# A change to a kernel

A Trainium2 kernel in raw Bass. Each change is traced through the code before it is run; then its result is given, and at the end why.

## The inputs

From the reference program:

~~~python
kernel_name = 'mk_gps_d2_gnn_r64_6ef481'
~~~

The reference program's inputs, by name, type and shape:

~~~text
x: float32 [128, 512]
src: int32 [2048]
dst: int32 [2048]
edge_weight: float32 [2048]
L0_gnn_W_gcn: float32 [2, 512, 512]
L0_gnn_b_gcn: float32 [2, 512]
L0_gnn_W_mlp: float32 [2, 512, 512]
L0_gnn_b_mlp: float32 [2, 512]
L0_mix_Wq: float32 [512, 512]
L0_mix_Wkv: float32 [1024, 512]
L0_ffn_Wg: float32 [512, 8]
L0_ffn_W1: float32 [8, 512, 1024]
L0_ffn_b1: float32 [8, 1024]
L0_ffn_W2: float32 [8, 1024, 512]
L0_ffn_b2: float32 [8, 512]
L1_gnn_W: float32 [512, 512]
L1_gnn_b: float32 [512]
L1_gnn_diffusion_weights: float32 [4]
L1_mix_W_qkv: float32 [512, 1536]
L1_mix_W_out: float32 [512, 512]
L1_mix_b_out: float32 [512]
L1_ffn_gate_w: float32 [512, 16]
L1_ffn_routing_bias: float32 [16]
L1_ffn_w1: float32 [16, 512, 1365]
L1_ffn_w2: float32 [16, 512, 1365]
L1_ffn_w3: float32 [16, 1365, 512]
L1_ffn_sw1: float32 [512, 1365]
L1_ffn_sw2: float32 [512, 1365]
L1_ffn_sw3: float32 [1365, 512]
~~~

## The kernel

This version passes the check below. Parts that the changes do not touch are left out, as marked.

~~~python
import numpy as np
import concourse.bass as bass
from concourse import mybir
ALU = mybir.AluOpType
ACT = mybir.ActivationFunctionType
AX_X = mybir.AxisListType.X
F32 = mybir.dt.float32
F32R = mybir.dt.float32r
I32 = mybir.dt.int32
P = 128
D = 512
KT = D // P
EDGES = 2048
ET = EDGES // P
EQ = 4
HEADS = 8
DH = D // HEADS
PAIRS = HEADS // 2
PW = 2 * (DH + 1)
# ... lines 20 to 22 left out
EG = P // TOP0
GROUPS = E0 // EG
CHUNKS0 = F0 // D
E1 = 16
K1 = 4
F1 = 1365
NE = E1 + 1
CHUNK = [(0, 512), (512, 512), (1024, F1 - 1024)]
NC = len(CHUNK)
FT = -(-F1 // P)
LAST_ROWS = F1 - (FT - 1) * P
# ... lines 34 to 40 stand in the diff
S_OWN = CW // P
S_TAIL = CW - S_OWN * P
S_TILES = S_OWN + 1
assert S_TAIL <= FEW and HALVES * S_OWN + 1 == FT
S_CHUNK = [(0, 512), (512, CW - 512)]
# ... lines 46 to 55 stand in the diff
FULL = [m for m in range(NE) if KINDS[m] == "D"]
SPARSE = [m for m in range(NE) if KINDS[m] == "S"]
assert len(KINDS) == NE and len(FULL) == 1 + BUSY and len(SPARSE) == E1 - BUSY
COUNTED, PLACED, POSITIONED, TURNED, GATED = range(1, 6)
CHOSEN, ORDERED, POSITIONS, PLAIN, PLAIN_T = range(1, 6)
FIRST_GATHER, REST_GATHER = 1, 2
SPREADS = [(0, 4), (4, 4), (8, E1 - BUSY - 8)]
# ... lines 63 to 68 left out
SLOT = 3 * D
# ... lines 70 to 72 left out
TINY = 1e-37
LAST_EXPERTS = [slice(0, EG // 2), slice(EG // 2, EG)]
HALF = [slice(0, D // 2), slice(D // 2, D)]
HALF_T = [slice(0, KT // 2), slice(KT // 2, KT)]
FIRST = [(0, slice(0, 1)), (0, slice(1, 2)), (1, slice(2, 4))]
def even(n):
    return n + n % 2
# ... lines 80 to 86 stand in the diff
    size_w = KT * D * 4
    size_pair = 2 * SLOT * 4
    def slot_at(i):
        return base + size_set * i
    def place(name, shape, dt, at):
        return nc.alloc_sbuf_tensor_at(name, shape, dt, offset=at)
    class Cursor:
        def __init__(self, at):
            self.at = at
        def __call__(self, name, shape, dt=F32):
            t = place(name, shape, dt, self.at)
            self.at += up32(int(np.prod(shape[1:])) * 4)
            return t
    w_set = [place(f"w_set{i}", [P, KT, EG, D], F32, slot_at(i)) for i in range(SLOTS)]
# ... lines 101 to 115 left out
    wk1_sb = c("wk1_sb", [P, KT, D])
    wq1_sb = c("wq1_sb", [P, KT, D])
    wv1_sb = c("wv1_sb", [P, KT, D])
    gnn_w_sb = c("gnn_w_sb", [P, KT, D])
    wout_sb = c("wout_sb", [P, KT, 2 + D])
    wout_sum = wout_sb[:, :, 1:2]
    at_tail = c.at
# ... lines 123 to 137 stand in the diff
    hots = c("hots", [P, len(SPARSE), FEW])
    gates = c("gates", [P, len(SPARSE), FEW])
    hS = c("hS", [P, S_TILES, P])
    hTS = c("hTS", [P, S_TILES, P])
    y_sb = c("y_sb", [P, D])
    order_row = c("order_row", [E1, E1])
    order_col = c("order_col", [E1, 1])
# ... lines 145 to 154 left out
    assert c.at <= at_tail
    c = Cursor(pair_at[1] + size_pair)
# ... lines 157 to 159 left out
    assert c.at <= slot_at(3)
# ... lines 161 to 163 left out
    at_x2 = d.at
# ... lines 165 to 168 left out
    at_xT = d.at
# ... lines 170 to 174 left out
    xsT = place("xsT", [P, KT, P], F32, at_xT)
    ident = d("ident", [P, P])
# ... lines 177 to 186 left out
    def part(i):
# ... lines 188 to 220 left out
    act_a = d("act_a", [P, F1])
# ... lines 222 to 236 left out
    gnn_b_row = place("gnn_b_row", [1, D], F32, e.at)
# ... lines 238 to 251 left out
    assert max(d.at, e.at, f.at) <= nc.sbuf_usable_end, (d.at, e.at)
    ps = nc.alloc_psum_tensor("ps", [P, 8, 512], F32)
    def bank(i):
        return ps[:, i, :]
    def tiles(i):
        return ps[:, i, :].rearrange("p (t n) -> p t n", t=KT)
    def row_of(i):
        return ps[:, i:i + NC, :].rearrange("p b n -> p (b n)")[:, 0:F1]
    def half_tiles(i, b):
        return ps[:, i + b, HALF[0]].rearrange("p (t n) -> p t n", t=KT // 2)
    def half_bank(i):
        return ps[:, i, HALF[0]]
    x2_ps = [half_bank(4), half_bank(7)]
    unit_1_ps = [half_bank(2), half_bank(3)]
    wout_halves = [ps[:, 2, 0:1 + D // 2], half_bank(6)]
    x_parts, x3_parts = ([tiles(i)[:, 0:n] for i, n in zip(banks, (1, 1, 2))] for banks in ((0, 2, 6), (3, 5, 4)))
    mix_halves = [ps[:, i, HALF[0]].rearrange("p (t n) -> p t n", t=KT // 2) for i in (0, 7)]
    mean2_ps = ps[:, 5, 0:2]
    plan = Cursor(0)
    def plan_cols(n):
        plan.at += n
        return slice(plan.at - n, plan.at)
    gate1_out = bank(7)[:, plan_cols(E1)]
    counts_row, counts_col = bank(7)[0:E1, plan_cols(E1)], bank(7)[0:E1, plan_cols(2)][:, 0:1]
    chosenT_ps, beforeT_ps, plainT_ps = (bank(7)[0:E1, plan_cols(P)] for _ in range(3))
# ... lines 277 to 279 left out
    assert plan.at <= 512
    def both_halves(i):
        return ps[:, i:i + 2, HALF[0]].rearrange("p b (t n) -> p b t n", t=KT // 2)
    last_halves = [half_bank(7), half_bank(6)]
    sum_halves = [half_bank(0), half_bank(1)]
    first_gathered = bank(6)[:, 0:KT * FEW]
# ... lines 286 to 292 stand in the diff
        return nc.alloc_semaphore(name)
    ld_x, ld_small, ld_rows = sem("ld_x"), sem("ld_small"), sem("ld_rows")
    ld_k, ld_q, ld_v, ld_gnn_w, ld_wout = sem("ld_k"), sem("ld_q"), sem("ld_v"), sem("ld_gnn_w"), sem("ld_wout")
    ld_gcn = [sem(f"ld_gcn{i}") for i in range(2)]
    ld_mlp = [sem(f"ld_mlp{i}") for i in range(2)]
    ld_b, ld_l1_rows = sem("ld_b"), sem("ld_l1_rows")
    ld_set = [[sem(f"ld_set{i}_{t}") for t in range(KT)] for i in range(SLOTS)]
# ... lines 300 to 305 stand in the diff
    var_ready, rstd_ready = sem("var_ready"), sem("rstd_ready")
    deg_ready, dinv_ready = sem("deg_ready"), sem("dinv_ready")
    xn_ready, xnT_ps, xnT_ready = sem("xn_ready"), sem("xnT_ps"), sem("xnT_ready")
    hot_ready, hot_used = sem("hot_ready"), sem("hot_used")
    adj1_ready, adjT_ps, adjT_ready = sem("adj1_ready"), sem("adjT_ps"), sem("adjT_ready")
    y_ps, y_ready = sem("y_ps"), sem("y_ready")
# ... lines 312 to 332 left out
    hi_ready, lo_ready, used, pads = sem("hi_ready"), sem("lo_ready"), sem("used"), sem("pads")
    act_ready, h_ready = sem("act_ready"), sem("h_ready")
    raw_used, hTS_ready, y_few_ready, added = (sem(n) for n in ("raw_used", "hTS_ready", "y_few_ready", "added"))
    plan_ready, plan_ps, table_ready = (sem(n) for n in ("plan_ready", "plan_ps", "table_ready"))
    rows_ready, hots_ready, gates_ready, round_ps, round_ready = (sem(n) for n in ("rows_ready", "hots_ready", "gates_ready", "round_ps", "round_ready"))
    hT_ps, hT_hi_ready, hT_lo_ready = sem("hT_ps"), sem("hT_hi_ready"), sem("hT_lo_ready")
    last_ps, sum_ps, out_ready, out_stored = sem("last_ps"), sem("sum_ps"), sem("out_ready"), sem("out_stored")
# ... lines 340 to 350 left out
    unit_of, few_of = {}, {}
    for m in range(NE + 1):
        for part, e, n in ((0, m, KT), (2, m - 1, W3_UNITS), (1, m, KT)):
# ... lines 354 to 367 left out
    def turned(m):
        return sum(len(HT_CHUNK) if is_full(i) else len(S_HT) for i in range(m))
    def full_no(m):
        return FULL.index(m)
    def few_no(m):
        return SPARSE.index(m)
    def own_rows(g):
        return slice(FEW * g, FEW * g + FEW)
    def quarter(g):
        return slice(LEAST * g, LEAST * g + LEAST)
    block = nc.Block()
    with block as blk:
        @blk.sync
        def _(sp):
            sp.dma_start(x0[:], x).then_inc(ld_x, 16)
            sp.dma_start(wk0_sb[:], wk0).then_inc(ld_k, 16)
            sp.dma_start(wq0_sb[:], wq0).then_inc(ld_q, 16)
            sp.dma_start(gcn0_sb[:], gcn_w[0]).then_inc(ld_gcn[0], 16)
            sp.dma_start(wv0_sb[:], wv0).then_inc(ld_v, 16)
            sp.dma_start(mlp0_sb[:], mlp_w[0]).then_inc(ld_mlp[0], 16)
            sp.dma_start(gcn1_sb[:], gcn_w[1]).then_inc(ld_gcn[1], 16)
            sp.dma_start(mlp1_sb[:], mlp_w[1]).then_inc(ld_mlp[1], 16)
            def load_set(g, r, w, t):
                slot = set_no(g, r, w) % SLOTS
                source = (w1_0, w2_0)[w]
                if set_no(g, r, w) == SETS - 1 and t == KT - 1:
                    for own, landed in zip(LAST_EXPERTS, (ld_set[slot][t], ld_last_experts)):
                        sp.dma_start(w_set[slot][:, t, own], source[g, r, :, t, own]).then_inc(landed, 16)
                    return
                sp.dma_start(w_set[slot][:, t], source[g, r, :, t]).then_inc(ld_set[slot][t], 16)
            for r in range(CHUNKS0):
                for t in range(KT):
                    load_set(0, r, 0, t)
                if r == 0:
                    sp.wait_ge(hot_used, ET // EQ)
            for t in range(KT):
                load_set(0, 0, 1, t)
            sp.wait_ge(k_ps, 1)
            load_set(0, 1, 1, 0)
            sp.wait_ge(q_ps, 1)
            load_set(0, 1, 1, 1)
            sp.wait_ge(y_ps, 1)
            load_set(0, 1, 1, 2)
            sp.wait_ge(v_ps, 1)
            load_set(0, 1, 1, 3)
            sp.wait_ge(mlp_ps, 1)
            load_set(1, 0, 0, 0)
            sp.wait_ge(gcn_ps, 2)
            load_set(1, 0, 0, 1)
            sp.wait_ge(mlp_ps, 2)
            load_set(1, 0, 0, 2)
            load_set(1, 0, 0, 3)
            for g, r, w in ((1, 1, 0), (1, 0, 1), (1, 1, 1)):
                for t in range(KT):
                    sp.wait_ge(ffn_used, used_of(set_no(g, r, w) - SLOTS, t))
                    load_set(g, r, w, t)
            def load_up(raw, landed, w, j):
                ks = slice(ROWS * j, ROWS * j + ROWS)
                sp.dma_start(raw[:, ks], w[:, ks]).then_inc(landed[j], 16)
            for t, (to, w, landed) in enumerate(((wk1_sb, wk1, ld_k), (wq1_sb, wq1, ld_q), (wv1_sb, wv1, ld_v))):
                sp.wait_ge(ffn_used, used_of(set_no(0, 1, 1), t))
                sp.dma_start(to[:], w).then_inc(landed, 16)
            sp.wait_ge(ffn_used, used_of(set_no(1, 1, 0), KT - 1))
            load_up(w1_all, ld_up[0], sw1, 0)
            sp.dma_start(gnn_w_sb[:], gnn_w).then_inc(ld_gnn_w, 16)
            sp.dma_start(wout_sb[:, :, 2:2 + D], wout).then_inc(ld_wout, 16)
            def load_down(w, u):
                t0, n = DOWN[u]
                sp.dma_start(w3_raw[:, t0:t0 + n], w[:, t0:t0 + n]).then_inc(ld_down[u], 16)
            def one(w, i):
                return w[bass.ds(i, 1)].rearrange("a p t n -> (a p) t n")
            def wait_unused(m, part, k):
                if is_full(m):
                    sp.wait_ge(lo_ready, unit_of[m, part, k] + 1)
                else:
                    sp.wait_ge(raw_used, few_of[m, part, k] + 1)
            def next_up(m, part, w):
                for j in range(KT // ROWS):
                    wait_unused(m - 1, part, ROWS * j + ROWS - 1)
                    load_up((w1_all, w2_all)[part], ld_up[part], w, j)
            def next_down(m, e):
                w = one(w3, e + 1) if is_full(m) else one(w3s, e)
                for u in range(W3_UNITS):
                    wait_unused(m - 1, 2, u)
                    load_down(w, u)
            sp.wait_ge(unit_ps, 2)
            sp.dma_start(bout_all[:], row(bout).to_broadcast([P, D])).then_inc(ld_l1_rows, 16)
            load_up(w1_all, ld_up[0], sw1, 1)
            for j in range(KT // ROWS):
                load_up(w2_all, ld_up[1], sw2, j)
            for u in range(W3_UNITS):
                load_down(w3[0], u)
            sp.wait_ge(table_ready, 1)
            expert_now, expert_then = None, None
            for m in range(1, NE):
                at = FULL.index(m) - 1 if is_full(m) else BUSY + SPARSE.index(m)
                expert_now = sp.value_load(table[0:1, at:at + 1], min_val=0, max_val=E1 - 1)
                next_up(m, 0, one(w1, expert_now))
                if m > 1:
# ... lines 467 to 478 stand in the diff
            sp.wait_ge(out_stored, 32)
        @blk.gpsimd
        def _(pool):
            pg = nc.gpsimd
            n = [0]
            def then(ins):
# ... lines 485 to 489 left out
            then(pg.memset(ident[:], 0.0))
            pg.affine_select(out=ident[:], in_=ident[:], compare_op=ALU.not_equal, fill=1.0, base=0,
# ... lines 492 to 528 left out
        def _(act):
# ... lines 530 to 535 left out
            def copy_xnT(l, i):
                act.wait_ge(xnT_ps, l + 1)
                a.copy(xnT[:], tiles(i)).then_inc(xnT_ready, 1)
# ... lines 539 to 544 left out
            def copy_v(l):
                act.wait_ge(v_ps, l + 1)
                v_in = bank(4).rearrange("p (h v) -> p h v", h=HEADS)
                if l == 0:
                    a.copy(v_aug[:, :, 0:DH], v_in).then_inc(v_ready, 1)
# ... lines 550 to 552 left out
            def copy_ah(i):
                act.wait_ge(ah_ps, i + 1)
                a.copy(ahT[:], tiles(1)).then_inc(ah_ready, 1)
# ... lines 556 to 560 left out
            a.copy(y[:], bank(1)).then_inc(y_ready, 1)
# ... lines 562 to 569 left out
            act.dma_start(gnn_b_row[:], row(gnn_b)).then_inc(ld_gnn_b, 16)
# ... lines 571 to 586 left out
            for i, (_, ts) in enumerate(FIRST):
                act.wait_ge(xnT_ps, 3 + i)
                a.copy(xnT[:, ts], x_parts[i]).then_inc(xnT_ready, 1)
            act.wait_ge(var_ready, 3)
            for b in range(2):
                a.copy(x2[:, HALF[b]], x2_ps[b]).then_inc(x2_ready, 1)
            def hi_up(g, raw, landed, e):
                act.wait_ge(landed, 16 * (e + 1))
                if g >= PAIRS_N:
                    act.wait_ge(used, g - PAIRS_N + 1)
                a.copy(s_hi[pair_of(g)][:, 0:F1], raw[:, 0:F1]).then_inc(hi_ready, 1)
# ... lines 598 to 601 left out
            def hi_w3(e, u):
                t0, n = DOWN[u]
                g = unit_w3(e, u)
                act.wait_ge(ld_down[u], 16 * (e + 1))
                act.wait_ge(used, g - PAIRS_N + 1)
                a.copy(s_hi[pair_of(g)][:, 0:n * D], w3_raw[:, t0:t0 + n].rearrange("p t n -> p (t n)")).then_inc(hi_ready, 1)
            def silu(e):
                act.wait_ge(used, unit_w1(e, KT - 1) + 1)
                if e > 0:
                    act.wait_ge(h_ready, e)
                else:
                    act.wait_ge(rstd_ready, 4)
                a.activation(act_a[:], row_of(0), ACT.Silu, scale=rstd[:]).then_inc(act_ready, 1)
            def silu_few(e):
                act.wait_ge(raw_used, few_of[e, 0, KT - 1] + 1)
                act.wait_ge(h_ready, e)
                a.activation(act_a[:, 0:CW], few_row(0), ACT.Silu).then_inc(act_ready, 1)
            def hT_to_hi(e, c):
                act.wait_ge(hT_ps, turned(e) + c + 1)
                t0, n = HT_CHUNK[c]
                a.copy(hT_hi[:, t0:t0 + n], tiles(NC + c)[:, 0:n]).then_inc(hT_hi_ready, 1)
            def copy_hTS(e, c):
                act.wait_ge(hT_ps, turned(e) + c + 1)
                t0, n = S_HT[c]
                a.copy(hTS[:, t0:t0 + n], tiles(NC + c)[:, 0:n]).then_inc(hTS_ready, 1)
            def copy_first_gather():
                act.wait_ge(round_ps, FIRST_GATHER)
                a.copy(exS[:, :, 0:FEW], first_gathered.rearrange("p (t n) -> p t n", t=KT)).then_inc(round_ready, 1)
            def copy_gathered(k):
                act.wait_ge(round_ps, REST_GATHER + k)
                a.copy(exS[:, k, FEW:FEW * len(SPARSE)], rounds[k]).then_inc(round_ready, 1)
            def copy_spread(b):
                act.wait_ge(round_ps, REST_GATHER + KT + b)
                q0, n = SPREADS[b]
                a.copy(spread[:, q0:q0 + n], rounds[KT + b].rearrange("p (t n) -> p t n", t=KT)[:, 0:n]).then_inc(round_ready, 1)
# ... lines 637 to 641 left out
            a.copy(zT[:], tiles(0)).then_inc(zT_ready, 1)
# ... lines 643 to 648 left out
            for b in range(2):
                act.wait_ge(mixT_ps, 1 + b)
                a.copy(mixT[:, HALF_T[b]], mix_halves[b]).then_inc(mixT_ready, 1)
# ... lines 652 to 657 left out
            for i, (_, ts) in enumerate(FIRST):
                act.wait_ge(xnT_ps, 6 + i)
                a.copy(xT_hi[:, ts], x3_parts[i]).then_inc(x_hi_ready, 1)
# ... lines 661 to 682 left out
            for chunk in range(NC):
# ... lines 684 to 698 left out
            for m in range(2, NE):
# ... lines 700 to 708 left out
                    hi_w2(m, 3)
                elif is_full(m - 1):
                    end_full(m - 1)
                    silu_few(m)
                else:
                    copy_hTS(m - 1, 0)
# ... lines 715 to 724 stand in the diff
            n_seq = [0]
            def then(ins):
                n_seq[0] += 1
                ins.then_inc(seq, 1)
                dve.wait_ge(seq, n_seq[0])
            def variance(x_in):
# ... lines 731 to 733 left out
            def normalise(l, x_in):
                dve.wait_ge(rstd_ready, l + 1)
                v.tensor_scalar(xn[:], x_in, mean_var[:, 0:1], rstd[:], ALU.subtract, ALU.mult).then_inc(xn_ready, 1)
# ... lines 737 to 746 left out
            def scale_xT():
                dve.wait_ge(scale_ps, 1)
                dve.wait_ge(xnT_ready, 5)
                v.tensor_tensor(xsT[:], xnT[:], bank(2)[:, 0:P].unsqueeze(1).to_broadcast([P, KT, P]),
                                ALU.mult).then_inc(xsT_ready, 1)
            def scaled_keys():
                dve.wait_ge(k_ps, 2)
                v.tensor_scalar(neg_k[:], bank(3), rstd[:], 0.0, ALU.mult, ALU.min).then_inc(negk_ready, 1)
                then(v.tensor_scalar(k_phi[:], bank(3), rstd[:], 0.0, ALU.mult, ALU.max))
# ... lines 756 to 758 left out
            def negative(ready, i, neg, done):
                dve.wait_ge(*ready)
                v.tensor_scalar(neg[:], bank(i), 0.0, None, ALU.min).then_inc(done, 1)
            def phi(z, ready, i, neg, done):
                dve.wait_ge(*ready)
                v.scalar_tensor_tensor(z, bank(i), 0.0, neg[:], ALU.max, ALU.add).then_inc(done, 1)
# ... lines 765 to 772 left out
            def keep_diagonal(l):
                dve.wait_ge(kv_ps, l + 1)
                kv = ps[:, 5:7, 0:2 * PW].rearrange("p b (i c) -> p b i c", i=2)
                own = kv_diag[:].rearrange("p (b i) c -> p b i c", i=2)
                for half in range(2):
                    rows, cols = slice(DH * half, DH * half + DH), slice(PW // 2 * half, PW // 2 * half + PW // 2)
                    last = v.tensor_copy(own[rows, :, :, cols], kv[rows, :, :, cols])
                last.then_inc(kv_ready, 1)
            def attended(l):
# ... lines 782 to 786 left out
                v.tensor_tensor(mix[:].rearrange("p (b h c) -> p b h c", b=2, c=DH), o[:, :, :, 0:DH],
                                r.unsqueeze(3).to_broadcast([P, 2, HEADS // 2, DH]), ALU.mult).then_inc(mix_ready, 1)
            def attended_half(b):
# ... lines 790 to 794 left out
                v.tensor_tensor(mix[:, HALF[b]].rearrange("p (h c) -> p h c", c=DH), o[:, :, 0:DH],
                                r.unsqueeze(2).to_broadcast([P, HEADS // 2, DH]), ALU.mult).then_inc(mix_ready, 1)
# ... lines 797 to 811 left out
            def lo_w3(e, u):
                t0, tiles_n = DOWN[u]
# ... lines 814 to 832 left out
            cols = iota[:].unsqueeze(1).to_broadcast([P, EQ, P])
            for q in range(ET // EQ):
# ... lines 835 to 842 left out
                v.tensor_tensor(hot[:, :, 1], hot[:, :, 2].bitcast(F32), of_edge(ew_lo), ALU.mult).then_inc(hot_ready, 1)
# ... lines 844 to 852 left out
            v.tensor_scalar(adj1[:], adj1[:], deg[:, 2:3], None, ALU.mult).then_inc(adj1_ready, 1)
# ... lines 854 to 871 left out
            v.tensor_scalar(poly_a[:, 0], cnt[:, 1], small[:, 5:6], None, ALU.mult).then_inc(poly_ready, 1)
# ... lines 873 to 880 left out
            v.scalar_tensor_tensor(polyT[:], poly_bank(3), diff_w[:, 3:4], polyT[:], ALU.mult, ALU.add).then_inc(poly_ready, 1)
# ... lines 882 to 890 left out
            v.tensor_scalar(small[:, 0:1], small[:, 2:3], -1.0, None, ALU.mult).then_inc(max0_ready, 1)
            dve.wait_ge(exp0_ready, 1)
            then(v.reciprocal(small[:, 3:4], small[:, 1:2]))
            v.tensor_scalar(probs0[:], probs0[:], small[:, 3:4], None, ALU.mult).then_inc(probs_ready, 1)
            dve.wait_ge(probs_bc, 1)
            def choose(g):
                every = bank(5 + g).rearrange("p (e m) -> p e m", m=P)
                own = probs0[:, EG * g:EG * g + EG]
# ... lines 899 to 906 left out
                v.tensor_tensor(hot_gate[g][:], hot_tok[g][:], own.unsqueeze(2).to_broadcast([P, EG, TOP0]),
                                ALU.mult).then_inc(hot_gate_ready, 1)
            def copy_exT(g):
                dve.wait_ge(gather_ps, g + 1)
                v.tensor_copy(exT[g][:], tiles(1)).then_inc(exT_ready, 1)
# ... lines 912 to 914 left out
            def copy_midT(g, r):
                dve.wait_ge(midT_ps, CHUNKS0 * g + r + 1)
                v.tensor_copy(midT[r][:], tiles(0)).then_inc(midT_ready, 1)
# ... lines 918 to 933 left out
            for b, ts in FIRST:
                dve.wait_ge(ffn0_ps, b + 1)
                cols = slice(P * ts.start, P * ts.stop)
                own = slice(P * (ts.start - KT // 2 * b), P * (ts.stop - KT // 2 * b))
                v.tensor_scalar(xn[:, cols], x2_ps[b][:, own], mean2, None, ALU.subtract).then_inc(xn_ready, 1)
# ... lines 939 to 941 left out
            v.tensor_scalar(scaled_polyT, polyT[:], rstd[:], None, ALU.mult).then_inc(scaled_poly_ready, 1)
# ... lines 943 to 972 left out
            def gated(e):
                dve.wait_ge(act_ready, e + 1)
                dve.wait_ge(used, unit_w2(e, KT - 1) + 1)
                if e > 0:
                    dve.wait_ge(hT_ps, turned(e))
                gate = scaled_gate[:, full_no(e) - 1:full_no(e)] if e > 0 else weights1[:, 0:1]
                v.scalar_tensor_tensor(h[:, 0:F1], act_a[:], gate, row_of(NC), ALU.mult, ALU.mult).then_inc(h_ready, 1)
            def gated_tails():
                for g in range(HALVES):
                    own = own_rows(g)
# ... lines 983 to 985 left out
            def gated_few(e):
                dve.wait_ge(act_ready, e + 1)
                dve.wait_ge(raw_used, few_of[e, 1, KT - 1] + 1)
                dve.wait_ge(hT_ps, turned(e))
                rows = hS[:].rearrange("p t n -> p (t n)")
                v.tensor_tensor(rows[:, 0:S_OWN * P], act_a[:, 0:S_OWN * P], few_row(NC)[:, 0:S_OWN * P], ALU.mult)
                gated_tails().then_inc(h_ready, 1)
            def copy_y(e):
                dve.wait_ge(raw_used, few_of[e, 2, W3_UNITS - 1] + 1)
                if few_no(e) > 0:
                    dve.wait_ge(added, few_no(e))
                v.tensor_copy(y_sb[:], bank(7)).then_inc(y_few_ready, 1)
            def hT_to_lo(e, c):
                dve.wait_ge(hT_hi_ready, NC * full_no(e) + c + 1)
                t0, n = HT_CHUNK[c]
                v.tensor_tensor(hT_lo[:, t0:t0 + n], tiles(NC + c)[:, 0:n], hT_hi[:, t0:t0 + n].bitcast(F32),
                                ALU.subtract).then_inc(hT_lo_ready, 1)
            def router_max():
# ... lines 1004 to 1007 left out
                v.tensor_scalar(small[:, 0:1], small[:, 2:3], -1.0, None, ALU.mult).then_inc(negmax1_ready, 1)
            def choose():
                other = logits1[:].unsqueeze(1).to_broadcast([P, E1, E1])
                own = logits1[:].unsqueeze(2).to_broadcast([P, E1, E1])
# ... lines 1012 to 1016 left out
            def plan_order():
# ... lines 1018 to 1024 left out
                v.scalar_tensor_tensor(positionT[:], beforeT_ps, 1.0, chosenT[:], ALU.add, ALU.mult).then_inc(plan_ready, 1)
# ... lines 1026 to 1032 left out
            def routed_gates():
# ... lines 1034 to 1039 left out
                v.tensor_scalar(plain[:], w, small[:, 7:8], None, ALU.mult).then_inc(plan_ready, 1)
# ... lines 1041 to 1043 left out
            def plan_gates():
# ... lines 1045 to 1048 left out
                v.tensor_tensor(gates[:], hots[:], gate_at[:, BUSY:E1].unsqueeze(2).to_broadcast(each), ALU.mult).then_inc(gates_ready, 1)
# ... lines 1050 to 1058 left out
            v.memset(hS[:, S_OWN], 0.0)
# ... lines 1060 to 1078 left out
            for m in range(2, NE):
# ... lines 1080 to 1088 left out
                    lo_w2(m, 2)
                    lo_w2(m, 3)
                elif is_full(m - 1):
                    end_full(m - 1)
                else:
                    gated_few(m - 1)
                    copy_y(m - 1)
# ... lines 1096 to 1106 stand in the diff
                    dve.wait_ge(added, few_no(last))
                v.tensor_copy(y_sb[:, HALF[b]], last_halves[b]).then_inc(y_few_ready, 1)
            dve.wait_ge(x3_ready, 1)
            for b in range(2):
                dve.wait_ge(sum_ps, b + 1)
                v.tensor_tensor(xn[:, HALF[b]], sum_halves[b], x3[:, HALF[b]], ALU.add).then_inc(out_ready, 1)
        @blk.tensor
        def _(pe):
            t_ = nc.tensor
            mm = t_.matmul
            def transpose_x(l, i):
                pe.wait_ge(xn_ready, l + 1)
                for k in range(KT):
                    last = t_.transpose(tiles(i)[:, k], xn[:, P * k:P * k + P], ident[:])
                last.then_inc(xnT_ps, 1)
            def transpose_parts(rows_ready, rows, to):
                for i, (_, ts) in enumerate(FIRST):
                    pe.wait_ge(xn_ready, rows_ready[i])
                    for t in range(ts.start, ts.stop):
                        last = t_.transpose(to[i][:, t - ts.start], rows[:, P * t:P * t + P], ident[:])
                    last.then_inc(xnT_ps, 1)
            def project_q(w, rows, ms=range(KT)):
                for m in ms:
                    for k in range(KT):
                        last = mm(tiles(2)[:, m], w[:, k, P * m:P * m + P], rows[:, k], start=(k == 0), stop=(k == KT - 1))
                if KT - 1 in ms:
                    last.then_inc(q_ps, 1)
            def project_kv(i, done, w, ks=range(KT)):
                for k in ks:
                    last = mm(bank(i), xnT[:, k], w[:, k], start=(k == 0), stop=(k == KT - 1))
                if KT - 1 in ks:
                    last.then_inc(done, 1)
            def keys_values(l):
                pe.wait_ge(kphi_ready, l + 1)
                pe.wait_ge(v_ready, l + 1)
                for p in range(PAIRS):
                    last = mm(ps[:, 5 + p // 2, PW * (p % 2):PW * (p % 2) + PW], k_phi[:, P * p:P * p + P],
                              v_aug[:, 2 * p:2 * p + 2].rearrange("p h c -> p (h c)"), start=True, stop=True)
                last.then_inc(kv_ps, 1)
            def attend(l):
                pe.wait_ge(kv_ready, l + 1)
                pe.wait_ge(qphi_ready, l + 1)
                for p in range(PAIRS):
                    last = mm(ps[:, 3 + p // 2, PW * (p % 2):PW * (p % 2) + PW], q_phi[:, p], kv_diag[:, p], start=True, stop=True)
# ... lines 1151 to 1153 left out
            def neighbours(rows, i, done, adj=adjT):
                for k in range(KT):
                    last = mm(tiles(i)[:, k], rows[:, P * k:P * k + P], adj[:], start=True, stop=True)
                last.then_inc(done, 1)
# ... lines 1158 to 1197 left out
            def keep_warm_briefly(steps, i):
                for _ in range(steps):
                    mm(tiles(i)[:, 0], ident[:], ones[:], start=True, stop=True)
# ... lines 1201 to 1221 left out
            t_.transpose(bank(5)[:, P:2 * P], cnt[:, 0], ident[:]).then_inc(adjT_ps, 1)
# ... lines 1223 to 1263 left out
            def transpose_gate(g):
                pe.wait_ge(hot_gate_ready, g + 1)
                pe.wait_ge(exT_ready, g + 1)
                t_.transpose(bank(1)[:, 0:P], hot_gate[g][:].rearrange("p j t -> p (j t)"), ident[:]).then_inc(gateT_ps, 1)
            def ffn_up(g, r, t):
                n = set_no(g, r, 0)
                pe.wait_ge(ld_set[n % SLOTS][t], loads_of(n))
                for j in range(EG):
                    own = slice(TOP0 * j, TOP0 * j + TOP0)
                    last = mm(bank(3 + CHUNKS0 * g + r)[own], exT[g][:, t, own], w_set[n % SLOTS][:, t, j], start=False, stop=True,
                              skip_group_check=True)
# ... lines 1275 to 1282 left out
            def ffn_down(g, r, t):
                n = set_no(g, r, 1)
                pe.wait_ge(ld_set[n % SLOTS][t], loads_of(n))
                for j in range(EG):
                    own = slice(TOP0 * j, TOP0 * j + TOP0)
                    last = mm(bank(2)[own], midT[r][:, t, own], w_set[n % SLOTS][:, t, j], start=False, stop=True,
                              skip_group_check=True)
                last.then_inc(ffn_used, 1)
            def ffn_down_halves(r, t):
# ... lines 1292 to 1294 left out
                def experts(b, js):
                    for j in js:
                        own = slice(TOP0 * j, TOP0 * j + TOP0)
                        last = mm(unit_1_ps[b][own], midT[r][:, t, own], w_set[n % SLOTS][:, t, j, HALF[b]], start=False, stop=True,
                                  skip_group_check=True)
# ... lines 1300 to 1316 left out
            def mean_of_x1_and_first():
                mm(mean2_ps, ident[:], sums_first, start=True, stop=True)
                mm(mean2_ps[:, 0:1], scatter[0][:], unit_sum[:, 0:1], start=False, stop=True, skip_group_check=True)
            def scatter_last(b):
                mm(x2_ps[b], scatter[1][:], unit_out[:, HALF[b]], start=False, stop=True, skip_group_check=True).then_inc(ffn0_ps, 1)
            def mean_of_last():
                mm(mean2_ps, scatter[1][:], unit_sum[:, 1:3], start=False, stop=True, skip_group_check=True).then_inc(mean2_ps_ready, 1)
            pe.wait_ge(probs_ready, 1)
            for e in range(E0):
                last = t_.transpose(ps[:, 5 + e // KT, P * (e % KT):P * (e % KT) + P],
                                    probs0[:, e:e + 1].to_broadcast([P, P]), ident[:])
# ... lines 1328 to 1359 left out
            pe.wait_ge(midT_ready, 3)
            for t in range(KT):
                ffn_down_halves(0, t)
            transpose_mid(1, 1)
            pe.wait_ge(poly_sums_ready, 1)
            pe.wait_ge(ld_gnn_b, 16)
# ... lines 1366 to 1371 stand in the diff
            pe.wait_ge(unit_ready, 3)
            mean_of_last()
            scatter_last(1)
            transpose_parts((3, 4, 5), xn, x_parts)
            pe.wait_ge(ld_k, 32)
            for i, (_, ts) in enumerate(FIRST):
# ... lines 1378 to 1380 left out
            t_.transpose(bank(2)[:, 0:P], rstd[:].to_broadcast([P, P]), ident[:]).then_inc(scale_ps, 1)
# ... lines 1382 to 1391 left out
            def diffused(ks, cols=slice(0, D)):
                for k in ks:
                    last = mm(bank(1)[:, cols], zT[:, k], gnn_w_sb[:, k, cols], start=False, stop=(k == KT - 1 and cols == HALF[1]))
# ... lines 1395 to 1399 left out
            diffused(range(3, KT), HALF[0])
            def transpose_mix(b):
                pe.wait_ge(mix_ready, 2 + b)
                for k in range(KT // 2):
                    at = P * (KT // 2 * b + k)
                    last = t_.transpose(mix_halves[b][:, k], mix[:, at:at + P], ident[:])
                last.then_inc(mixT_ps, 1)
            def project_out(b, ks):
                cols = (slice(1, 2 + D // 2), slice(2 + D // 2, 2 + D))[b]
                for k in ks:
                    last = mm(wout_halves[b], mixT[:, k], wout_sb[:, k, cols], start=(k == 0), stop=(k == KT - 1))
# ... lines 1411 to 1413 left out
            diffused(range(3, KT), HALF[1]).then_inc(gnn1_ps, 1)
# ... lines 1415 to 1432 left out
            def up_with_lo(g, i, k):
# ... lines 1434 to 1437 left out
                last.then_inc(used, 1)
# ... lines 1439 to 1441 left out
            def up_few(e, part, k):
                pe.wait_ge(ld_up[part][k // ROWS], 16 * (e + 1))
                w = (w1_raw, w2_raw)[part][k]
                tokens = slice(FEW * few_no(e), FEW * few_no(e) + FEW)
                for c0, n in S_CHUNK:
                    for g in range(HALVES):
                        last = mm(bank(NC * part + c0 // D)[FEW * g:FEW * g + FEW, 0:n], exS[:, k, tokens],
                                  w[:, CW * g + c0:CW * g + c0 + n], start=(k == 0), stop=(k == KT - 1), skip_group_check=True)
                last.then_inc(raw_used, 1)
            def up_least(e, part, k):
# ... lines 1452 to 1460 stand in the diff
                    pe.wait_ge(hT_lo_ready, NC * full_no(m) + NC)
                else:
                    pe.wait_ge(hTS_ready, len(S_HT) * few_no(m) + len(S_HT))
            def up_part(m, part, k):
                if k == 0 and m > 0:
                    if part == 0:
                        pe.wait_ge(act_ready, m)
                    else:
                        h_taken(m - 1)
                if is_full(m):
                    up(unit_of[m, part, k], NC * part, k)
                elif m == NE - 1:
                    up_least(m, part, k)
                else:
                    up_few(m, part, k)
            def transpose_h(e, c):
                pe.wait_ge(h_ready, e + 1)
                if is_full(e):
                    t0, n = HT_CHUNK[c]
                    for t in range(n):
                        last = t_.transpose(tiles(NC + c)[:, t], h[:, P * (t0 + t):P * (t0 + t) + P], ident[:])
                else:
                    t0, n = S_HT[c]
                    for t in range(n):
                        last = t_.transpose(tiles(NC + c)[:, t], hS[:, t0 + t], ident[:])
                last.then_inc(hT_ps, 1)
            def down(e, u):
                pe.wait_ge(lo_ready, unit_w3(e, u) + 1)
                pair = pair_of(unit_w3(e, u))
                t0, n = DOWN[u]
                for i in range(n):
                    t = t0 + i
                    if u == 0 and i == 0 or t % KT == 0:
                        pe.wait_ge(hT_lo_ready, NC * full_no(e) + t // KT + 1)
                    rows = LAST_ROWS if t == FT - 1 else P
                    for a, w in ((hT_hi, s_hi), (hT_hi, s_lo), (hT_lo, s_hi)):
                        first = e == 0 and t == 0 and a is hT_hi and w is s_hi
                        last = mm(bank(6), a[0:rows, t], w[pair][0:rows, D * i:D * i + D], start=first, stop=False,
                                  skip_group_check=True)
                last.then_inc(used, 1)
            def down_few(e, u):
                pe.wait_ge(ld_down[u], 16 * (e + 1))
                if u == 0:
                    pe.wait_ge(y_few_ready, few_no(e)) if few_no(e) > 0 else pe.wait_ge(round_ready, ROUNDS)
                t0, n = DOWN[u]
                for i in range(t0, t0 + n):
                    t, g = i // HALVES, i % HALVES
                    if g == 0 and t in (0, KT):
                        pe.wait_ge(hTS_ready, len(S_HT) * few_no(e) + t // KT + 1)
                    own = own_rows(g) if t < S_OWN else slice(0, P)
                    last = mm(bank(7)[own], hTS[:, t, own], w3_raw[:, i], start=(t == 0), stop=(t == S_OWN), skip_group_check=True)
                last.then_inc(raw_used, 1)
            def add_few(e):
                pe.wait_ge(y_few_ready, few_no(e) + 1)
                mm(bank(6), spread[:, few_no(e)], y_sb[:], start=False, stop=(e == NE - 2), skip_group_check=True).then_inc(added, 1)
# ... lines 1516 to 1535 left out
            def turn_gates():
                pe.wait_ge(plan_ready, PLAIN)
                mm(plainT_ps, plain[:], ident[:], start=True, stop=True).then_inc(plan_ps, 1)
# ... lines 1539 to 1548 left out
            def gather_few(k):
                if k == 0:
                    pe.wait_ge(act_ready, 1)
# ... lines 1552 to 1555 left out
            def spread_few(b):
# ... lines 1557 to 1559 left out
                for q in range(n):
                    if q0 + q == len(SPARSE) - 1:
                        for g in range(QUARTERS):
                            last = mm(rounds[KT + b][quarter(g), P * q:P * q + P], gates[:, q0 + q, 0:LEAST], ident[:], start=True, stop=True,
                                      skip_group_check=True)
                        continue
                    for g in range(HALVES):
                        last = mm(rounds[KT + b][FEW * g:FEW * g + FEW, P * q:P * q + P], gates[:, q0 + q], ident[:], start=True, stop=True,
                                  skip_group_check=True)
                last.then_inc(round_ps, 1)
            def first_expert():
# ... lines 1571 to 1582 left out
                up_with_hi(unit_w2(0, 2), NC, 2)
                gather_first()
                up_with_lo(unit_w2(0, 2), NC, 2)
# ... lines 1586 to 1591 left out
            for m in range(1, NE):
# ... lines 1593 to 1598 left out
                for c in range(NC if is_full(m - 1) else len(S_HT)):
# ... lines 1600 to 1607 left out
                for u in range(W3_UNITS):
# ... lines 1609 to 1615 left out
                        spread_few(u - 1)
                for k in range(KT):
                    up_part(m, 1, k)
                    if k == (1 if m == NE - 1 else 2) and not is_full(m - 1):
                        add_few(m - 1)
                if m == 1:
                    pe.wait_ge(round_ready, ROUNDS)
# ... lines 1623 to 1646 stand in the diff
def by_tile(w):
    return np.ascontiguousarray(w.reshape(-1, P, w.shape[-1]).transpose(1, 0, 2))
def up_rows(w):
    padded = np.zeros((*w.shape[:-1], HALVES * CW), w.dtype)
    padded[..., :F1] = w
    return padded.reshape(*w.shape[:-2], KT, P, HALVES * CW).swapaxes(-3, -2)
def down_rows(shared, routed):
    full = np.zeros((NE, FT * P, D), shared.dtype)
    full[0, :F1] = shared
    full[1:, :F1] = routed
    dense = full.reshape(NE, FT, P, D).swapaxes(1, 2)
    halves = full[1:, :HALVES * CW].reshape(E1, HALVES, CW, D)
    few = np.zeros((E1, P, FT, D), shared.dtype)
    own = halves[:, :, :S_OWN * P].reshape(E1, HALVES, S_OWN, P, D)
# ... lines 1661 to 1678 stand in the diff
    small += [np.tile(i["L1_ffn_routing_bias"], (P, 1))]
    return {
        "x": i["x"], "small_in": np.concatenate(small, axis=1),
        "gcn_w": np.stack([by_tile(w) for w in gcn_w]),
        "mlp_w": np.stack([by_tile(w) for w in mlp_w]),
        "mlp_b": i["L0_gnn_b_mlp"].reshape(1, 2, D),
        "wq0": by_tile(i["L0_mix_Wq"].T), "wk0": by_tile(wkv[:D].T), "wv0": by_tile(wkv[D:].T),
        "w1_0": w1_0, "b1_0": i["L0_ffn_b1"], "w2_0": w2_0, "b2_0": i["L0_ffn_b2"],
        "gnn_w": by_tile(i["L1_gnn_W"]), "gnn_b": i["L1_gnn_b"],
# ... lines 1688 to 1694 stand in the diff
    from concourse.bass_utils import run_bass_kernel_spmd
    nc = bacc.Bacc("TRN2", target_bir_lowering=False, num_devices=1)
    arrays, args = {}, []
    for name, laid in laid_out({k: np.asarray(v) for k, v in inputs.items()}).items():
        a = np.ascontiguousarray(laid)
        arrays[f"in_{name}"] = a
        args.append(nc.dram_tensor(f"in_{name}", a.shape, mybir.dt.from_np(a.dtype), kind="ExternalInput").ap())
# ... lines 1702 to 1705 left out
~~~

## The check

Each version is built for the chip and then run in the instruction-level simulator with its race detector on. The run must end, and the outputs must be finite and agree with the reference within bounds. A version can fail by a data race, a semaphore race, a deadlock, NaN or inf, wrong values, a read of memory that it has not written, or a refusal by the build. The simulator fills memory that was never written with NaN and refuses most reads of bytes that still belong to an earlier tile.

## Change 1, to the kernel above

~~~diff
--- before.py
+++ after.py
@@ -34,7 +34,6 @@
 DOWN = [(0, 3), (3, 3), (6, 3), (9, FT - 9)]
 HT_CHUNK = [(0, 4), (4, 4), (8, FT - 8)]
 W3_UNITS = len(DOWN)
-LEAST_DOWN = [(0, 3), (3, 3), (6, 2), (8, 4)]
 FEW = P // 2
 HALVES = P // FEW
 CW = -(-F1 // (2 * HALVES)) * 2
@@ -46,10 +45,10 @@
 S_HT = [(0, 4), (4, S_TILES - 4)]
 LEAST = P // 4
 QUARTERS = P // LEAST
-QW = HALVES * CW // QUARTERS
-Q_TILES = -(-QW // P)
-Q_TAIL = QW - (Q_TILES - 1) * P
-Q_LOADED = -(-Q_TAIL // 16) * 16
+Q_TILES = -(-FT // QUARTERS)
+Q_BANK = QUARTERS * P
+Q_LAST = HALVES * CW - (FT - 1) * P
+assert HALVES * CW > (Q_TILES - 1) * Q_BANK and (FT - 1) % QUARTERS == QUARTERS - 2
 assert E1 * (LEAST + 1) > P * K1
 BUSY = P * K1 // (FEW + 1)
 KINDS = "D" + "SD" * BUSY + "SS"
@@ -80,7 +79,7 @@
 def up32(n):
     return -(-n // 32) * 32
 def gps_kernel(nc, x, small_in, gcn_w, mlp_w, mlp_b, wq0, wk0, wv0, w1_0, b1_0, w2_0, b2_0,
-               gnn_w, gnn_b, wq1, wk1, wv1, wout, bout, w1, w2, sw1, sw2, w3, w3s, w3q, out):
+               gnn_w, gnn_b, wq1, wk1, wv1, wout, bout, w1, w2, sw1, sw2, w3, w3s, out):
     base = up32(nc.sbuf_base)
     size_set = KT * EG * D * 4
     at_d = base + SLOTS * size_set + 32
@@ -123,15 +122,14 @@
     c = Cursor(slot_at(0))
     w1_all, w2_all = (c(f"{name}_all", [P, KT, HALVES * CW]) for name in ("w1", "w2"))
     w1_raw, w2_raw = ([t[:, k] for k in range(KT)] for t in (w1_all, w2_all))
-    at_w3 = c.at
     w3_raw = c("w3_raw", [P, FT, D])
-    w3_least = place("w3_least", [P, Q_TILES * QUARTERS, D], F32, at_w3)
     bout_all = c("bout_all", [P, D])
-    assert Q_TILES * QUARTERS == FT + 1
     pair_at = [c.at, c.at + size_pair, at_tail, at_tail + size_pair, slot_at(3)]
     assert c.at + 2 * size_pair <= slot_at(3) and at_tail + 2 * size_pair <= at_d
     s_hi = [place(f"s_hi{i}", [P, SLOT], F32R, at) for i, at in enumerate(pair_at)]
     s_lo = [place(f"s_lo{i}", [P, SLOT], F32R, at + SLOT * 4) for i, at in enumerate(pair_at)]
+    w3_last = place("w3_last", [P, FT, D], F32, pair_at[0])
+    assert pair_at[1] == pair_at[0] + size_pair and FT * D * 4 <= 2 * size_pair
     c = Cursor(slot_at(3) + size_pair)
     exS = c("exS", [P, KT, len(SPARSE) * FEW])
     spread = c("spread", [P, len(SPARSE), P])
@@ -286,7 +284,7 @@
     rounds = [bank(i) for i in (2, 2, 2, 2, 7, 2, 7)]
     def few_row(i):
         return ps[:, i:i + 2, :].rearrange("p b n -> p (b n)")[:, 0:CW]
-    least_rows = [ps[:, i, 0:QW] for i in (0, NC)]
+    least_rows = [ps[:, i, 0:Q_TILES * P] for i in (0, NC)]
     def poly_bank(k):
         return bank(6 - k % 2)[:, 3 * P:4 * P]
     def sem(name):
@@ -300,6 +298,7 @@
     ld_up = [[sem(f"ld_w{w}_{j}") for j in range(KT // ROWS)] for w in (1, 2)]
     ld_down = [sem(f"ld_w3_{u}") for u in range(W3_UNITS)]
     ld_last_experts = sem("ld_last_experts")
+    ld_last_down = [sem(f"ld_w3_last{u}") for u in range(W3_UNITS)]
     consts = sem("consts")
     pool_seq = sem("pool_seq")
     seq = sem("seq")
@@ -467,12 +466,10 @@
                     next_down(m - 1, expert_then)
                 next_up(m, 1, one(w2, expert_now))
                 expert_then = expert_now
-            w = one(w3q, expert_then)
-            for u in range(W3_UNITS):
-                wait_unused(NE - 2, 2, u)
-                t0, n = LEAST_DOWN[u]
-                loaded = slice(0, Q_LOADED if u == W3_UNITS - 1 else P)
-                sp.dma_start(w3_least[loaded, t0:t0 + n], w[loaded, t0:t0 + n]).then_inc(ld_down[u], 16)
+            w = one(w3, expert_then + 1)
+            sp.wait_ge(used, len(unit_of))
+            for t0, n in DOWN:
+                sp.dma_start(w3_last[:, t0:t0 + n], w[:, t0:t0 + n]).then_inc(ld_last_down[DOWN.index((t0, n))], 16)
             for b in range(2):
                 sp.wait_ge(out_ready, b + 1)
                 sp.dma_start(out[:, HALF[b]], xn[:, HALF[b]]).then_inc(out_stored, 16)
@@ -715,10 +712,9 @@
                     copy_hTS(m - 1, 1)
                     act.wait_ge(raw_used, few_of[m, 0, KT - 1] + 1)
                     act.wait_ge(h_ready, m)
-                    a.activation(act_a[:, 0:QW], least_rows[0], ACT.Silu).then_inc(act_ready, 1)
+                    a.activation(act_a[:, 0:Q_TILES * P], least_rows[0], ACT.Silu).then_inc(act_ready, 1)
             act.wait_ge(hT_ps, turned(NE - 1) + 1)
-            a.copy(hTS[:, 0:Q_TILES - 1], tiles(NC + 1)[:, 0:Q_TILES - 1])
-            a.copy(hTS[0:Q_TAIL, Q_TILES - 1], tiles(NC + 1)[0:Q_TAIL, Q_TILES - 1]).then_inc(hTS_ready, 1)
+            a.copy(hTS[:, 0:Q_TILES], tiles(NC + 1)[:, 0:Q_TILES]).then_inc(hTS_ready, 1)
         @blk.vector
         def _(dve):
             v = nc.vector
@@ -1096,11 +1092,17 @@
             last = NE - 1
             dve.wait_ge(added, few_no(last))
             v.scalar_tensor_tensor(x3[:], bank(6), minus_mean3, x3[:], ALU.subtract, ALU.add).then_inc(x3_ready, 1)
+            dve.wait_ge(hT_ps, turned(last))
+            rows = hS[:].rearrange("p t n -> p (t n)")
+            whole = (Q_TILES - 1) * P
+            own = [(slice(0, P), slice(0, whole)), (slice(0, 2 * LEAST), slice(whole, whole + P)),
+                   (slice(2 * LEAST, 3 * LEAST), slice(whole, whole + Q_LAST))]
+            v.memset(hS[2 * LEAST:P, Q_TILES - 1], 0.0)
             dve.wait_ge(act_ready, last + 1)
             dve.wait_ge(raw_used, few_of[last, 1, KT - 1] + 1)
-            dve.wait_ge(hT_ps, turned(last))
-            rows = hS[:].rearrange("p t n -> p (t n)")
-            v.tensor_tensor(rows[:, 0:QW], act_a[:, 0:QW], least_rows[1], ALU.mult).then_inc(h_ready, 1)
+            for tokens, cols in own:
+                done = v.tensor_tensor(rows[tokens, cols], act_a[tokens, cols], least_rows[1][tokens, cols], ALU.mult)
+            done.then_inc(h_ready, 1)
             for b in range(2):
                 dve.wait_ge(last_ps, b + 1)
                 if b == 0:
@@ -1366,6 +1368,8 @@
             mm(bank(1), poly_sums, gnn_b_row[:], start=True, stop=False)
             pe.wait_ge(midT_ready, 4)
             for t in range(KT):
+                if t > 0:
+                    keep_warm_briefly(2, 0)
                 ffn_down_halves(1, t)
             pe.wait_ge(unit_ready, 2)
             scatter_last(0)
@@ -1452,9 +1456,15 @@
                 pe.wait_ge(ld_up[part][k // ROWS], 16 * (e + 1))
                 w = (w1_raw, w2_raw)[part][k]
                 tokens = slice(FEW * few_no(e), FEW * few_no(e) + LEAST)
+                whole = (Q_TILES - 1) * P
                 for g in range(QUARTERS):
-                    last = mm(least_rows[part][quarter(g)], exS[:, k, tokens], w[:, QW * g:QW * g + QW], start=(k == 0), stop=(k == KT - 1),
-                              skip_group_check=True)
+                    mm(least_rows[part][quarter(g), 0:whole], exS[:, k, tokens],
+                       w[:, 0:(Q_TILES - 1) * Q_BANK].rearrange("p (t n) -> p t n", n=Q_BANK)[:, :, P * g:P * g + P],
+                       start=(k == 0), stop=(k == KT - 1), skip_group_check=True)
+                for i in range((Q_TILES - 1) * QUARTERS, FT):
+                    g, n = i % QUARTERS, P if i < FT - 1 else Q_LAST
+                    last = mm(least_rows[part][quarter(g), whole:whole + n], exS[:, k, tokens], w[:, P * i:P * i + n],
+                              start=(k == 0), stop=(k == KT - 1), skip_group_check=True)
                 last.then_inc(raw_used, 1)
             def h_taken(m):
                 if is_full(m):
@@ -1623,24 +1633,22 @@
             last_e = NE - 1
             pe.wait_ge(h_ready, NE)
             for t in range(Q_TILES):
-                n = P if t < Q_TILES - 1 else Q_TAIL
-                last = t_.transpose(tiles(NC + 1)[0:n, t], hS[:, t, 0:n], ident[:])
+                last = t_.transpose(tiles(NC + 1)[:, t], hS[:, t], ident[:])
             last.then_inc(hT_ps, 1)
             pe.wait_ge(x3_ready, 1)
-            landing = [t0 for t0, _ in LEAST_DOWN]
-            for b in range(2):
-                for i in range(Q_TILES * QUARTERS):
-                    t, g = i // QUARTERS, i % QUARTERS
-                    if b == 0:
-                        if i in landing:
-                            pe.wait_ge(ld_down[landing.index(i)], 16 * (last_e + 1))
-                        if i == 0:
-                            pe.wait_ge(y_few_ready, few_no(last_e))
-                            pe.wait_ge(hTS_ready, len(S_HT) * few_no(last_e) + 1)
-                    rows = slice(0, P if t < Q_TILES - 1 else Q_TAIL)
-                    last = mm(last_halves[b][quarter(g)], hTS[rows, t, quarter(g)], w3_least[rows, i, HALF[b]],
-                              start=(t == 0), stop=(t == Q_TILES - 1), skip_group_check=True)
-                last.then_inc(last_ps, 1)
+            def down_least(b, i):
+                t, g = i // QUARTERS, i % QUARTERS
+                return mm(last_halves[b][quarter(g)], hTS[:, t, quarter(g)], w3_last[:, i, HALF[b]],
+                          start=(t == 0), stop=(i + QUARTERS >= FT), skip_group_check=True)
+            pe.wait_ge(y_few_ready, few_no(last_e))
+            pe.wait_ge(hTS_ready, len(S_HT) * few_no(last_e) + 1)
+            for u, (t0, n) in enumerate(DOWN):
+                pe.wait_ge(ld_last_down[u], 16)
+                for b in range(2):
+                    for i in range(t0, t0 + n):
+                        last = down_least(b, i)
+                    if u == W3_UNITS - 1:
+                        last.then_inc(last_ps, 1)
             for b in range(2):
                 pe.wait_ge(y_few_ready, few_no(last_e) + 1 + b)
                 mm(sum_halves[b], spread[:, few_no(last_e)], y_sb[:, HALF[b]], start=True, stop=True).then_inc(sum_ps, 1)
@@ -1661,18 +1669,13 @@
     few[:, :, :HALVES * S_OWN] = own.transpose(0, 3, 2, 1, 4).reshape(E1, P, HALVES * S_OWN, D)
     for g in range(HALVES):
         few[:, FEW * g:FEW * g + S_TAIL, HALVES * S_OWN] = halves[:, g, S_OWN * P:]
-    least = np.zeros((E1, P, Q_TILES, QUARTERS, D), shared.dtype)
-    quarters = full[1:, :QUARTERS * QW].reshape(E1, QUARTERS, QW, D)
-    for t in range(Q_TILES):
-        own = quarters[:, :, P * t:P * t + P]
-        least[:, :own.shape[2], t] = own.swapaxes(1, 2)
-    return dense, few, least.reshape(E1, P, Q_TILES * QUARTERS, D)
+    return dense, few
 def laid_out(i):
     gcn_w, mlp_w = i["L0_gnn_W_gcn"], i["L0_gnn_W_mlp"]
     wkv, wqkv = i["L0_mix_Wkv"], i["L1_mix_W_qkv"]
     w1_0 = i["L0_ffn_W1"].reshape(GROUPS, EG, KT, P, CHUNKS0, D).transpose(0, 4, 3, 2, 1, 5)
     w2_0 = i["L0_ffn_W2"].reshape(GROUPS, EG, CHUNKS0, KT, P, D).transpose(0, 2, 4, 3, 1, 5)
-    w3, w3s, w3q = down_rows(i["L1_ffn_sw3"], i["L1_ffn_w3"])
+    w3, w3s = down_rows(i["L1_ffn_sw3"], i["L1_ffn_w3"])
     small = [i[k].reshape(P, ET).view(np.float32) for k in ("src", "dst", "edge_weight")]
     small += [i["L0_gnn_b_gcn"].reshape(2 * KT, P).T, np.tile(i["L1_gnn_diffusion_weights"], (P, 1))]
     small += [by_tile(i[k]).reshape(P, -1) for k in ("L0_ffn_Wg", "L1_ffn_gate_w")]
@@ -1688,7 +1691,7 @@
         "wq1": by_tile(wqkv[:, :D]), "wk1": by_tile(wqkv[:, D:2 * D]), "wv1": by_tile(wqkv[:, 2 * D:]),
         "wout": by_tile(i["L1_mix_W_out"]), "bout": i["L1_mix_b_out"],
         "w1": up_rows(i["L1_ffn_w1"]), "w2": up_rows(i["L1_ffn_w2"]), "sw1": up_rows(i["L1_ffn_sw1"]), "sw2": up_rows(i["L1_ffn_sw2"]),
-        "w3": w3, "w3s": w3s, "w3q": w3q,
+        "w3": w3, "w3s": w3s,
     }
 def kernel(**inputs):
     import concourse.bacc as bacc
~~~

### Trace

1. The hunks, in order.
- `LEAST_DOWN`, `QW`, `Q_TAIL` and `Q_LOADED` go; `Q_TILES` is redefined, and `Q_BANK` and `Q_LAST` are added.
- Input `w3q` is dropped.
- `w3_least` goes; `w3_last` is placed over pairs 0 and 1 of `s_hi`/`s_lo`.
- `least_rows` becomes `Q_TILES * P` columns of banks 0 and 3.
- Four semaphores `ld_last_down` are added.
- SP loads the last expert's `w3` into `w3_last` after a wait on `used`.
- ACT: wider silu, and one whole `hTS` copy.
- DVE: a memset and three products into `hS`.
- PE: `keep_warm_briefly(2, 0)`; a new `up_least`; whole transposes; a new `down_least`.
- Host: the layout `least` is removed.

2. Constants. F1=1365, so FT=11, CW=684 and HALVES*CW=1368. Q_TILES=ceil(11/4)=3, Q_BANK=512, Q_LAST=1368-1280=88. The assert reads 1368>1024 and 10%4==2, and it holds. BUSY=512//65=7 and NE=17; FULL ends at m=14, SPARSE has 9 members, and m=16 is number 8 of them. DOWN is (0,3),(3,3),(6,3),(9,2).

3. `w3_last` space and aliasing. It takes 11*512*4=22528 bytes; two pairs hold 2*12288=24576. The assert on `pair_at[1]` holds because the list is written that way. Could DMA bytes land while a full expert still reads the pairs? SP does `sp.wait_ge(used, len(unit_of))`. `last.then_inc(used, 1)` sits on the last matmul of each unit, and TensorE matmuls complete in program order. Each such matmul follows `lo_ready`, whose DVE producers read and wrote the pair before that. If `unit_of` holds exactly the full units, as its uses show, the last one belongs to m=14 and its readers and writers are done. The guard that fills `unit_of` is left out; nothing printed contradicts this reading.

4. Does SP hang there? Every earlier load (`next_up` of 16, `next_down` of 15) has been issued by then, and m=14's units wait for none of the new loads. No cycle. Each `ld_last_down[u]` gets one DMA of 16 and is waited at 16, so no other increment can meet it. `w3` index `expert_then + 1` is at most 16 of NE=17.

5. `keep_warm_briefly(2, 0)` writes bank 0, tile 0. Who still needs bank 0? `transpose_mid(1, 1)` ends in `copy_midT` from `tiles(0)`, and `pe.wait_ge(midT_ready, 4)` precedes the loop. `x_parts[0]` is written later. `unit_1_ps` uses banks 2 and 3. No printed line contradicts its being free.

6. `up_least`, by hand. For `part` 0 the target is bank 0, columns 0:384. At k=0 the first loop runs g=0..3: `least_rows[part][quarter(g), 0:whole]` with whole=256 and `start=(k == 0)`, so start is true. The moving operand is [128, 2, 128], two runs at a step of 512 from the 1024-column prefix; 256 elements match 256 output columns. The Trainium skill does not say that a matmul's operands must have equal dimension counts, so the verdict does not rest on that.
The second loop runs i=8,9,10: g=0,1,2, n=128,128,88, columns 256:384, 256:384, 256:344, again with `start=(k == 0)`.

7. Do the two groups share a zero region? `quarter(g)` is 32 partitions, exactly one quadrant, and both groups are in the same 2 KiB bank. The Trainium skill's PSUM page says that a `first_mm` matmul clears the bits of the whole bank on the quadrants it writes, whichever columns it writes, and that a second open group's `first_mm` makes the first group's next matmul overwrite.
Trace quadrant 0 of bank 0:
- k=0, wide matmul, start: bits cleared, then set on 0:256, data = term k=0.
- k=0, i=8, start: all bits of the quadrant cleared, then set on 256:384. Columns 0:256 keep their data with bits clear.
- k=1, wide matmul, start false: bits clear on 0:256, so term k=1 overwrites term k=0 and sets the bits.
- k=1, i=8: bits set on 256:384, so it adds.
- k=2 and k=3: both add.
Final columns 0:256 hold terms 1..3 only; columns 256:384 hold all four. Quadrants 1 and 2 behave the same through i=9 and i=10. Quadrant 3 has no second start (8..10 never gives g=3), so it is whole.

8. Could something close this? One escape is that the groups are not open together; but `up_least` is called once per k and both loops run inside it, so they interleave. Another is that `skip_group_check=True` changes the flags; passing it does not alter `start`. The older line had one matmul per quadrant and bank, so a single start. The unchanged `up_few` puts its chunks in separate banks through `c0 // D`, which stays clear of this hazard. Not closed: the terms of k=0 (128 of 512 input features) are lost for hidden tiles 0,1,2 and 4,5,6, in both `part` 0 and `part` 1.

9. DVE tail. `dve.wait_ge(hT_ps, turned(last))` precedes the memset, so PE has finished reading m=15's `hS`. The memset covers partitions 64:128 of tile 2; the products cover 0:256 on all partitions, 256:384 on 0:64, and 256:344 on 64:96. Tile 2 on quadrants 2 and 3 is therefore zero where no product lands. The third product overwrites memset bytes on the same engine: is that ordered? By the VectorE page's model of held instructions, an output starting in a different quadrant than the last output to SBUF waits for every earlier Vector instruction. The first product (quadrant 0 after the memset's quadrant 2) and the third (2 after 0) are such. Ordered.

10. The silu reads 0:384 on all partitions, including bank 0 columns 256:384 of quadrant 3 that this expert never wrote. Earlier `up_few` rows filled bank 0 up to 512, so those are finite, and the products never use them. No NaN.

11. Transpose and down. `tiles(NC + 1)` is bank 4, three tiles; `hTS_ready` is waited at 2*8+1=17, with 16 from earlier sparse experts plus one. `down_least` starts at t=0 once per quadrant in bank 7 (b=0) and bank 6 (b=1), with a single group per quadrant and bank, so each accumulates soundly. `stop` is true for i>=7. `w3` rows past F1 are zero from `full`. Bank 6 is free after `x3_ready`, and bank 7 after `y_few_ready`. This part closes.

12. Size of the error. The lost quarter of the contraction enters both factors of `silu(a) * b` for six of eleven hidden tiles, for each token sent to the last expert. It then reaches `out` through `spread`. It is finite and far above rounding for those tokens, provided the least loaded expert has any.

13. Weighing. The certain fault is the second `start` in `up_least`; it occurs on every schedule and raises no error, only wrong sums. The 3-D moving operand is a lesser doubt about the build. Forecast: the kernel builds and ends, and its output differs from the reference.

Verdict before the run: it gives wrong values (chance of passing: 8 in 100).

### Result

The version failed with a data race.

~~~text
RaceCondition: Single-core race (core 0)
WRITE(hS_90) without proper synchronization with prior op WRITE(hS_90) which is DVE instruction #317, but this WRITE is only synchronized with DVE instructions through #315.
Prior Instruction I-2292 : DVE Memset wait:S[hT_ps]>=40 out=[dt.float32@hS_90_set+49408:[[768, 64], [1, 128]]] mode=Const constant=0 
Current Instruction I-2297 : DVE TensorTensor out=[dt.float32@hS_90_set+49408:[[768, 32], [1, 88]]] in=[dt.float32@act_a_153_set+87616:[[1365, 32], [1, 88]], dt.float32@ps_set+263936:[[4096, 32], [1, 88]]] op=AluOpType.mult  update:S[h_ready]++1
Prior Instruction Traceback:
  File 
~~~

## Trying a fix

The message names DVE memset #317, on 64 partitions from 64 and 128 columns of `hS`, and a later product on 32 partitions and 88 columns at the same start address: the third entry of `own`, the one that updates `h_ready`. That product is synchronized with DVE only through #315, so the memset's completion is not covered. The added memset set this off; step 9 wrongly took a held start for synchronization. The traceback is cut. The repair makes DVE wait on the memset's own increment, which the printed `then` supplies through `seq`; the other products write other bytes. Apart from this race, steps 6 to 8 hold: two starts share one bank and quadrant. Placing `least_rows` across a bank boundary gives tile 2 its own bank.

~~~diff
--- before.py
+++ after.py
@@ -285,5 +285,5 @@
     def few_row(i):
         return ps[:, i:i + 2, :].rearrange("p b n -> p (b n)")[:, 0:CW]
-    least_rows = [ps[:, i, 0:Q_TILES * P] for i in (0, NC)]
+    least_rows = [ps[:, i:i + 2, :].rearrange("p b n -> p (b n)")[:, D - (Q_TILES - 1) * P:D + P] for i in (0, NC)]
     def poly_bank(k):
         return bank(6 - k % 2)[:, 3 * P:4 * P]
@@ -1098,5 +1098,5 @@
             own = [(slice(0, P), slice(0, whole)), (slice(0, 2 * LEAST), slice(whole, whole + P)),
                    (slice(2 * LEAST, 3 * LEAST), slice(whole, whole + Q_LAST))]
-            v.memset(hS[2 * LEAST:P, Q_TILES - 1], 0.0)
+            then(v.memset(hS[2 * LEAST:P, Q_TILES - 1], 0.0))
             dve.wait_ge(act_ready, last + 1)
             dve.wait_ge(raw_used, few_of[last, 1, KT - 1] + 1)
~~~

The wait on `seq` orders the memset before every product. Columns 256:640 of each bank pair put the wide matmul in banks 0 and 3 and tile 2 in banks 1 and 4, so no start clears another group's bits. `up_few` used the same banks and left finite values where silu reads extra columns. The final transpose reuses bank 4 only after `h_ready`. The remaining risk is a further fault after the products, in `down_least` or the stores. Chance of passing: 85 in 100.

The patched version passed the check.

The run confirms the patched version under the check, not on a chip. The wait on `seq` cures the race; it also holds the first two products, which write other bytes, until the memset ends. The move of `least_rows` removes the shared zero region that step 7 traced. Nothing that the change set out to do is undone.

## Why change 1 failed

The deciding rule comes from the message: two DVE writes of the same bytes need a proven order, and the order of the DVE queue is not taken as one. Before the change no memset stood here: one product wrote all its columns on every partition. On a chip, by the VectorE page's model, the first product already waits for the memset, since it starts in another quadrant; by that model only the checker objects.

The trace in hindsight. Step 9 met the exact pair, asked whether it was ordered and closed with "Ordered." It took the quadrant hold, a model of the silicon, as enough for the race detector. The printed code showed the gap: `v.memset(...)` has no `then_inc`, while `then` stands ready in the same block for dependent DVE instructions.

Steps 7, 8 and 13 made the second `start=(k == 0)` in `up_least` the fault that would decide the check. The failing run stopped at the race, and the patched version puts the two groups in different banks, so the runs shown leave open whether the check would have reported wrong values. By the PSUM page's rule that `first_mm` clears the whole bank on the written quadrants, the lines before the patch were a hazard on a chip.

To carry over. When a change adds a memset ahead of same-engine writes, intersect their partition and column ranges, and where they overlap look for a wait between them that covers the memset's completion. Here the waits on `act_ready` and `raw_used` stand between the two and do not cover it.
